# A change to a kernel

A Trainium2 kernel in Tile for eight cores. Each change is traced through the code before it is run; then its result is given, and at the end why.

## The inputs

From the reference program:

~~~python
kernel_name = 'mk_macaron_d1_jaxref_r8_e05bc9'
~~~

The reference program's inputs, by name, type and shape, before any split over the cores:

~~~text
L0_attn_x: bfloat16 [2, 1024, 128]
L0_attn_Wq: bfloat16 [128, 1024]
L0_attn_Wk: bfloat16 [128, 1024]
L0_attn_Wv: bfloat16 [128, 1024]
L0_attn_W_pre_th: bfloat16 [16, 16]
L0_attn_W_post_th: bfloat16 [16, 16]
L0_attn_mem_k: bfloat16 [16, 4, 64]
L0_attn_mem_v: bfloat16 [16, 4, 64]
L0_attn_head_scale_params: bfloat16 [1, 16, 1, 1]
L0_attn_Wg: bfloat16 [128, 1024]
L0_attn_bg: bfloat16 [1024]
L0_attn_Wo: bfloat16 [1024, 128]
L0_ffn_w_gate: bfloat16 [352, 128]
L0_ffn_w_up: bfloat16 [352, 128]
L0_ffn_w_down: bfloat16 [128, 352]
~~~

## The kernel

This version passes the check below. Parts that the changes do not touch are left out, as marked.

~~~python
from statistics import NormalDist
import concourse.bass as bass
import concourse.tile as tile
from concourse import mybir
F32 = mybir.dt.float32
BF = mybir.dt.bfloat16
FP = mybir.dt.float16
I32 = mybir.dt.int32
ALU = mybir.AluOpType
ACT = mybir.ActivationFunctionType
AX = mybir.AxisListType
PSUM = bass.MemoryType.PSUM
KIT = 5
NEG = -30000.0
MAGIC = 1.5 * 2.0 ** 22
RG = 16
ALL = [list(range(8))]
ORDER = [0, 1, 4, 5, 6, 7, 2, 3]
ACTIVE = 3
AGE = 0.15
TARGET = 59.5
def input_shard_spec() -> dict[str, tuple]:
    every = ("core_a", "core_b", "hbm")
    return {"L0_ffn_w_gate": (every, None), "L0_ffn_w_up": (every, None), "L0_ffn_w_down": (every, None)}
def width(rg):
    return 68 + 64 * rg
INF = 1e9
class Clock:
    bufs = {"big": 3, "small": 2}
    def __init__(self):
        self.free = {e: 0.0 for e in "TVAGS"}
        self.ready = {}
        self.rel = {r: [0.0] * n for r, n in self.bufs.items()}
        self.n = {r: 0 for r in self.bufs}
    def alloc(self, ring):
        i = self.n[ring] % self.bufs[ring]
        self.n[ring] += 1
        at, self.rel[ring][i] = self.rel[ring][i], INF
        return (ring, i, at)
    def release(self, h, at):
        self.rel[h[0]][h[1]] = at
    def start(self, eng, reads, rings):
        t = max([self.free[eng]] + [self.ready.get(r, INF if r[0] == "!" else 0.0) for r in reads])
        n = dict(self.n)
        for r in rings:
            t = max(t, self.rel[r][n[r] % self.bufs[r]])
            n[r] += 1
        return t
    def run(self, eng, cost, reads=(), write=None, at=0.0):
        t = max(self.start(eng, reads, ()), at if at < INF else 0.0) + cost
        self.free[eng] = t
        if write is not None:
            self.ready[write] = t + 0.13
        return t + 0.1
class K:
    def __init__(self, tc, ins, out):
        self.tc, self.nc, self.ins, self.out = tc, tc.nc, ins, out
        self.clk = Clock()
    def ptile(self, ring, shape, dtype, name):
        return (self.big if ring == "big" else self.small).tile(shape, dtype, tag=ring, name=name), self.clk.alloc(ring)
    def evac(self, dst, src, w, reads, write, accum=None, at=0.0):
        nc, clk = self.nc, self.clk
        ca, cv = 0.19 + w * 0.000833 + (0.09 if accum is not None else 0), 0.07 + w * 0.00104 + (0.06 if accum is not None else 0)
        if max(clk.free["A"], 0) + ca <= clk.free["V"] + cv:
            if accum is None:
                nc.scalar.copy(dst, src)
            else:
                nc.scalar.activation(dst, src, ACT.Identity, accum_out=accum)
            return clk.run("A", ca, reads, write, at)
        if accum is None:
            nc.vector.tensor_copy(out=dst, in_=src)
        else:
            nc.vector.tensor_scalar(out=dst, in0=src, scalar1=1.0, scalar2=0.0, op0=ALU.mult, op1=ALU.add, accum_out=accum)
        return clk.run("V", cv, reads, write, at)
    def quant(self, pool, x, P, T, out, tag):
        nc, V = self.nc, self.nc.vector
        nb = T // 16
        xb = x.rearrange("p (b k) -> p b k", k=16)
        s = pool.tile([P, nb], F32, name="qs" + tag)
        rs = pool.tile([P, nb], F32, name="qr" + tag)
        v = pool.tile([P, T], F32, name="qv" + tag)
        a = pool.tile([P, T], F32, name="qa" + tag)
        V.tensor_reduce(out=s[:], in_=xb, axis=AX.X, op=ALU.max, apply_absolute_value=True)
        V.tensor_scalar(out=s[:], in0=s[:], scalar1=1.0 / 6.0, scalar2=1e-12, op0=ALU.mult, op1=ALU.max)
        V.reciprocal(out=rs[:], in_=s[:])
        V.scalar_tensor_tensor(out=v[:].rearrange("p (b k) -> p b k", k=16), in0=xb, scalar=1.0 - 2.0 ** -22,
                               in1=rs[:].unsqueeze(2).broadcast_to([P, nb, 16]), op0=ALU.mult, op1=ALU.mult)
        V.tensor_scalar(out=a[:].bitcast(I32), in0=v[:].bitcast(I32), scalar1=0x7F800000, scalar2=None,
                        op0=ALU.bitwise_and)
        V.tensor_scalar(out=a[:], in0=a[:], scalar1=1.0, scalar2=MAGIC, op0=ALU.max, op1=ALU.mult)
        V.tensor_tensor(out=v[:], in0=v[:], in1=a[:], op=ALU.add)
        V.tensor_tensor(out=v[:], in0=v[:], in1=a[:], op=ALU.subtract)
        V.tensor_tensor(out=out.rearrange("p (b k) -> p b k", k=16), in0=v[:].rearrange("p (b k) -> p b k", k=16),
                        in1=s[:].unsqueeze(2).broadcast_to([P, nb, 16]), op=ALU.mult)
    def rsqrt(self, pool, x, P, n, tag):
        V = self.nc.vector
        y = pool.tile([P, n], F32, name="ry" + tag)
        u = pool.tile([P, n], F32, name="ru" + tag)
        V.tensor_scalar(out=y[:].bitcast(I32), in0=x.bitcast(I32), scalar1=-0.5, scalar2=1597463007.0, op0=ALU.mult, op1=ALU.add)
        for _ in range(3):
            V.scalar_tensor_tensor(out=u[:], in0=x, scalar=-0.5, in1=y[:], op0=ALU.mult, op1=ALU.mult)
            V.tensor_tensor(out=u[:], in0=u[:], in1=y[:], op=ALU.mult)
            V.scalar_tensor_tensor(out=y[:], in0=u[:], scalar=1.5, in1=y[:], op0=ALU.add, op1=ALU.mult)
        return y
    def layernorm(self, pool, x, n, out, tag, act):
        nc, V = self.nc, self.nc.vector
        st = pool.tile([128, n, 6], F32, name="st" + tag)
        mv = pool.tile([128, n, 2], F32, name="mv" + tag)
        ve = pool.tile([128, n], F32, name="ve" + tag)
# ... lines 110 to 113 left out
        V.tensor_scalar(out=ve[:], in0=mv[:, :, 1], scalar1=1e-5, scalar2=None, op0=ALU.add)
        if act:
            r = pool.tile([128, n], F32, name="rr" + tag)
# ... lines 117 to 123 left out
    def ffn(self, pool, x, tag, dst, act):
        nc, V, clk = self.nc, self.nc.vector, self.clk
        k = "ffn" + tag
        ln = pool.tile([128, 1, 128], F32, name="ln" + tag)
        self.layernorm(pool, x, 1, ln, tag, act)
        clk.run("V", 2.2, (k,), k)
        yield "V", (k,), ()
        xq = pool.tile([128, 128], F32, name="xq" + tag)
        self.quant(pool, ln[:, 0, :], 128, 128, xq[:], "x" + tag)
        clk.run("V", 2.7, (k,), k)
        yield "T", (k,), ("small",)
        tp, hd = self.ptile("small", [128, 128], F32, "tpx")
        nc.tensor.transpose(tp[:], xq[:], self.idf[:])
        clk.run("T", 0.3, (k,), k)
        xT = pool.tile([128, 128], F32, name="xT" + tag)
        nc.scalar.copy(xT[:], tp[:])
        clk.release(hd, clk.run("A", 0.3, (k,), k))
        yield "T", (k,), ("big",)
        wg, wu = self.fw[:, :, 0:44], self.fw[:, :, 44:88]
        gu, hd = self.ptile("big", [128, 1024], F32, "gu")
        nc.tensor.matmul(gu[:, 0:352], lhsT=xT[:], rhs=wg, start=True, stop=True)
        nc.tensor.matmul(gu[:, 512:864], lhsT=xT[:], rhs=wu, start=True, stop=True)
        clk.run("T", 1.5, (k,), k)
        h = pool.tile([128, 352], F32, name="h" + tag)
        hq = pool.tile([128, 352], F32, name="hq" + tag)
        th = pool.tile([128, 352], F32, name="th" + tag)
        nc.scalar.activation(th[:], gu[:, 0:352], ACT.Tanh, scale=0.5)
        clk.run("A", 0.5, (k,), k)
        yield "V", (k,), ()
        V.scalar_tensor_tensor(out=th[:], in0=th[:], scalar=1.0, in1=gu[:, 0:352], op0=ALU.add, op1=ALU.mult)
        V.scalar_tensor_tensor(out=h[:], in0=th[:], scalar=0.5, in1=gu[:, 512:864], op0=ALU.mult, op1=ALU.mult)
        clk.release(hd, clk.run("V", 1.0, (k,), k))
        self.quant(pool, h[:], 128, 352, hq[:], "h" + tag)
        clk.run("V", 4.0, (k,), k)
        yield "T", (k,), ("small",)
        hp, hd = self.ptile("small", [128, 4, 128], F32, "tph")
        for c in range(4):
            nc.tensor.transpose(hp[0:88, c, :], hq[:, 88 * c:88 * (c + 1)], self.idf[:])
        clk.run("T", 1.0, (k,), k)
        hT = pool.tile([128, 4, 128], F32, name="hT" + tag)
        nc.scalar.copy(hT[0:88], hp[0:88])
        clk.release(hd, clk.run("A", 0.6, (k,), k))
        yield "T", (k,), ("small",)
        dn, hd = self.ptile("small", [128, 128], F32, "dn")
        for c in range(4):
            o = 88 + 32 * (c % 2) + 16 * (c // 2)
            nc.tensor.matmul(dn[:], lhsT=hT[0:88, c, :], rhs=self.fw[0:88, :, o:o + 16], start=(c == 0), stop=(c == 3))
        clk.run("T", 1.0, (k,), k)
        dst(dn)
        clk.release(hd, clk.run("V", 0.3, (k,), k))
    def build(self):
        tc, nc = self.tc, self.nc
        with tc.tile_pool(name="const", bufs=1) as const, \
                tc.tile_pool(name="big", bufs=3, space=PSUM) as self.big, \
                tc.tile_pool(name="small", bufs=2, space=PSUM) as self.small:
            self.const = const
            with tc.tile_pool(name="fr", bufs=1) as self.fr:
                self.loads()
                self.front()
            with tc.tile_pool(name="work", bufs=1, reuse_waits="tile") as self.work:
                self.attention()
    def loads(self):
        tc, nc, ins, const, fr = self.tc, self.nc, self.ins, self.const, self.fr
        V, G = nc.vector, nc.gpsimd
        pid = nc.sync.partition_id()
        xs = ins["L0_attn_x"].rearrange("b (t p c) d -> c b p t d", c=4, p=128)
        self.xi = const.tile([128, 2, 128], BF, name="xi")
        nc.sync.dma_start(out=self.xi[:], in_=xs[bass.ds(pid % 4, 1), bass.ds(pid // 4, 1)].rearrange("o q p t d -> p (o q t) d"))
        self.wraw = fr.tile([128, 304], BF, name="wraw")
        G.memset(self.wraw[:], 0.0)
        nc.scalar.dma_start(out=self.wraw[0:44, 0:128], in_=ins["L0_ffn_w_gate"][:, :])
        nc.scalar.dma_start(out=self.wraw[44:88, 0:128], in_=ins["L0_ffn_w_up"][:, :])
        for h in range(2):
            nc.scalar.dma_start(out=self.wraw[16 * h:16 * h + 16, 128:304], in_=ins["L0_ffn_w_down"][:, 176 * h:176 * h + 176])
        self.W = {}
        for k in ("Wk", "Wq", "Wv", "Wg"):
            self.W[k] = const.tile([128, 1024], BF, name=k)
            nc.sync.dma_start(out=self.W[k][:], in_=ins["L0_attn_" + k][:, :])
        self.wpre = const.tile([16, 16], BF, name="wpre")
        nc.scalar.dma_start(out=self.wpre[:], in_=ins["L0_attn_W_pre_th"][:, :])
        self.wpost = const.tile([16, 16], BF, name="wpost")
        nc.scalar.dma_start(out=self.wpost[:], in_=ins["L0_attn_W_post_th"][:, :])
        self.mk = const.tile([32, 2, 64], BF, name="mk")
# ... lines 207 to 209 left out
        self.mvs = const.tile([4, 16, 64], BF, name="mvs")
        nc.sync.dma_start(out=self.mvs[:], in_=ins["L0_attn_mem_v"].rearrange("h n d -> n h d"))
        self.hs = const.tile([16, 1], BF, name="hs")
        nc.scalar.dma_start(out=self.hs[:], in_=ins["L0_attn_head_scale_params"].rearrange("o h a b -> h (o a b)"))
        self.bg8 = const.tile([8, 128], BF, name="bg8")
        nc.scalar.dma_start(out=self.bg8[:], in_=ins["L0_attn_bg"].rearrange("(c p) -> c p", p=128))
        self.Wo = const.tile([128, 8, 128], BF, name="Wo")
        nc.sync.dma_start(out=self.Wo[:], in_=ins["L0_attn_Wo"].rearrange("(c p) n -> p c n", p=128))
        idf = self.idf = const.tile([128, 128], F32, name="idf")
        G.memset(idf[:], 1.0)
        G.affine_select(out=idf[:], in_=idf[:], compare_op=ALU.is_equal, fill=0.0, base=0, pattern=[[-1, 128]], channel_multiplier=1)
        self.ident = const.tile([128, 128], FP, name="ident")
        G.tensor_copy(out=self.ident[:], in_=idf[:])
        self.identb = const.tile([128, 128], BF, name="identb")
        G.tensor_copy(out=self.identb[:], in_=idf[:])
        self.blk = const.tile([128, 8, 16], BF, name="blk")
        G.memset(self.blk[:], 0.0)
        for g in range(2):
            for ch in range(8):
                G.memset(self.blk[64 * g:64 * g + 64, ch, 2 * ch + g:2 * ch + g + 1], 1.0)
        self.selk = const.tile([64, 16, 64], BF, name="selk")
        G.memset(self.selk[:], 0.0)
        G.tensor_copy(out=self.selk[0:16], in_=idf[0:16, 0:16].unsqueeze(2).broadcast_to([16, 16, 64]))
        G.tensor_copy(out=self.selk[32:48], in_=idf[32:48, 32:48].unsqueeze(2).broadcast_to([16, 16, 64]))
        self.QB = const.tile([128, 8, RG, 2, 16], FP, name="QB")
        G.memset(self.QB[:], 0.0)
        self.hl = [[const.tile([64, 128], BF, name="hl%d%d" % (t, w)) for w in range(2)] for t in range(2)]
# ... lines 237 to 239 left out
    def ffn_weights(self):
        tc, nc, fr, const = self.tc, self.nc, self.fr, self.const
        wq = fr.tile([128, 304], F32, name="wq")
        self.quant(fr, self.wraw[:], 128, 304, wq[:], "w")
        yield
        pay = fr.tile([128, 152], F32, name="pay")
        nc.gpsimd.memset(pay[:], 0.0)
        tp = self.small.tile([128, 152], F32, tag="small", name="tpw")
        nc.tensor.transpose(tp[:, 0:88], wq[0:88, 0:128], self.idf[0:88, 0:88])
        for j in range(2):
            nc.tensor.transpose(tp[0:88, 88 + 32 * j:120 + 32 * j], wq[0:32, 128 + 88 * j:216 + 88 * j], self.idf[0:32, 0:32])
        nc.scalar.copy(pay[:, 0:88], tp[:, 0:88])
        nc.scalar.copy(pay[0:88, 88:152], tp[0:88, 88:152])
        self.fw = const.tile([128, 8, 152], F32, name="fw")
# ... lines 254 to 258 left out
    def consts(self):
        tc, nc, const = self.tc, self.nc, self.const
        V, G = nc.vector, nc.gpsimd
        idf = self.idf
        E = const.tile([128, 16], F32, name="E")
        V.tensor_reduce(out=E[:], in_=idf[:].rearrange("p (g i) -> p i g", i=16), axis=AX.X, op=ALU.add)
        wsc = const.tile([16, 2, 16], F32, name="wsc")
        hsf = const.tile([16, 1], F32, name="hsf")
# ... lines 267 to 269 left out
        sel = const.tile([16, 16, 16], F32, name="sel")
# ... lines 271 to 273 left out
        for which in range(2):
            pt = self.small.tile([16, 16], F32, tag="small", name="pt")
            nc.tensor.matmul(pt[:], lhsT=wsc[:, which, :], rhs=idf[0:16, 0:16], start=True, stop=True)
            wT = const.tile([16, 16], F32, name="wT%d" % which)
            nc.scalar.copy(wT[:], pt[:])
            px = self.small.tile([128, 2, 16], F32, tag="small", name="px")
            for a in range(2):
                nc.tensor.matmul(px[:, a, :], lhsT=sel[:, 8 * a:8 * a + 8, :].rearrange("p g i -> p (g i)"), rhs=wT[:], start=True, stop=True)
            pxs = const.tile([128, 2, 16], F32, name="pxs%d" % which)
            nc.scalar.copy(pxs[:], px[:])
            row = []
            for a in range(2):
                m = const.tile([128, 16, 16], FP, name="mix%d%d" % (which, a))
# ... lines 287 to 291 left out
        s4 = const.tile([128, 1], F32, name="s4")
        iot = const.tile([128, 16], F32, name="iot")
        G.iota(iot[:], pattern=[[4, 16]], base=0, channel_multiplier=0, allow_small_or_imprecise_dtypes=True)
        cv = const.tile([128, 4], F32, name="cv")
        G.iota(cv[:], pattern=[[1, 4]], base=0, channel_multiplier=0, allow_small_or_imprecise_dtypes=True)
        iou = const.tile([128, 64], F32, name="iou")
# ... lines 298 to 300 left out
        junk = const.tile([128, 16], F32, name="junk16")
        V.tensor_tensor(out=junk[:], in0=iot[:], in1=E[:], op=ALU.mult)
        V.tensor_reduce(out=s4[:], in_=junk[:], axis=AX.X, op=ALU.add)
        V.tensor_tensor(out=s4[:], in0=s4[:], in1=cv[:, bass.ds(vpid % 4, 1)], op=ALU.add)
        self.zmask = const.tile([128, 64], FP, name="zmask")
        V.tensor_scalar(out=self.zmask[:], in0=iou[:], scalar1=s4[:], scalar2=NEG, op0=ALU.is_gt, op1=ALU.mult)
        yield
        pb = self.small.tile([128, 8], F32, tag="small", name="pb")
        nc.tensor.matmul(pb[:], lhsT=self.bg8[:], rhs=self.identb[0:8, 0:8], start=True, stop=True)
        self.bgh = const.tile([128, 8], F32, name="bgh")
        nc.scalar.activation(self.bgh[:], pb[:], ACT.Copy, scale=0.5)
        mk = self.mk
        ss = const.tile([32, 2], F32, name="mkss")
        mj = const.tile([32, 64], F32, name="mkj")
        for g in range(2):
            V.scalar_tensor_tensor(out=mj[:], in0=mk[:, g, :], scalar=1.0, in1=mk[:, g, :], op0=ALU.mult, op1=ALU.mult, accum_out=ss[:, g:g + 1])
        V.tensor_scalar(out=ss[:], in0=ss[:], scalar1=1e-24, scalar2=None, op0=ALU.max)
        nc.scalar.activation(ss[:], ss[:], ACT.Sqrt)
        V.reciprocal(out=ss[:], in_=ss[:])
        yield
        mkn = const.tile([32, 128], FP, name="mkn")
        for g in range(2):
            V.tensor_scalar(out=mkn[:, 64 * g:64 * g + 64], in0=mk[:, g, :], scalar1=ss[:, g:g + 1], scalar2=None, op0=ALU.mult)
        pm = self.small.tile([128, 32], FP, tag="small", name="pm")
        nc.tensor.transpose(pm[:], mkn[:], self.ident[0:32, 0:32])
        self.kmem = const.tile([128, 8, 4], FP, name="kmem")
        nc.scalar.copy(self.kmem[:], pm[:].rearrange("p (c n) -> p c n", n=4))
        self.cc = {n: const.tile([128, 32], F32, name="c" + n) for n in ("fix", "inv", "f", "sl", "thr", "ja", "jb")}
        cc = self.cc
        V.tensor_scalar(out=cc["fix"][:], in0=s4[:].broadcast_to([128, 32]), scalar1=-63.0, scalar2=NEG, op0=ALU.add, op1=ALU.mult)
        V.memset(cc["fix"][:, 30:32], 0.0)
        nd = NormalDist()
        for rg in range(RG):
# ... lines 334 to 336 left out
            N = n1 + 32.0
# ... lines 338 to 347 left out
        V.tensor_tensor(out=cc["inv"][:], in0=cc["inv"][:], in1=s4[:].broadcast_to([128, 32]), op=ALU.add)
        V.memset(cc["inv"][:, 30:32], 964.0)
        V.reciprocal(out=cc["inv"][:], in_=cc["inv"][:])
        self.iota8 = const.tile([128, 8], F32, name="iota8")
        G.iota(self.iota8[:], pattern=[[1, 8]], base=0, channel_multiplier=0, allow_small_or_imprecise_dtypes=True)
        yield
    def count_on_act(self, rg, b):
        return b == 1 and rg % 2 == 1
    def normed(self, wname, xT, hl, out, scale):
        nc, V, fr = self.nc, self.nc.vector, self.fr
        clk, k = self.clk, "norm%s%d" % (wname, id(hl))
        yield "T", (k,), ("big", "small")
        ps, hd = self.ptile("big", [128, 8, 128], F32, "pj")
        sq = fr.tile([128, 8, 128], BF, name="sq", bufs=2)
# ... lines 362 to 367 left out
        pss, hds = self.ptile("small", [16, 128], F32, "pss")
# ... lines 369 to 371 left out
        r = fr.tile([16, 128], F32, name="rn", bufs=2)
        V.tensor_scalar(out=r[:], in0=pss[:], scalar1=1e-24, scalar2=None, op0=ALU.max)
# ... lines 374 to 377 left out
        V.reciprocal(out=r[:], in_=r[:])
        V.tensor_copy(out=hl[0:16], in_=r[:])
        V.tensor_tensor(out=hl[32:48], in0=r[:], in1=hl[0:16], op=ALU.subtract)
        clk.run("V", 1.4, (k,), k)
        rb, hdr = self.ptile("big", [128, 8, 128], F32, "pj")
# ... lines 383 to 385 left out
        rbs = fr.tile([128, 8, 128], F32, name="rbs", bufs=2)
# ... lines 387 to 389 left out
        V.tensor_tensor(out=out, in0=ps[:], in1=rbs[:], op=ALU.mult)
        clk.release(hd, clk.run("V", 1.2, (k,), k))
    def allgather(self, out, src):
        tc = self.tc
        with tc.collective(replica_groups=ALL, shared_outs=[out], sems=1) as cc:
            (recv,) = cc.sems
            cc.remote_dma_broadcast_einops(out, src, remote_sem=recv, repeat="R p f -> S p R f")
            cc.wait_inc(recv, 16, acquire=[out])
    def front_half(self, t):
        tc, nc, const, fr = self.tc, self.nc, self.const, self.fr
        V = nc.vector
        tg = "f%d" % t
        x0 = const.tile([128, 1, 128], F32, name="x0" + tg)
        V.tensor_copy(out=x0[:, 0, :], in_=self.xi[:, t, :])
        x1 = const.tile([128, 1, 128], F32, name="x1" + tg)
        self.x1.append(x1)
        def fin(dn):
            V.scalar_tensor_tensor(out=x1[:, 0, :], in0=dn[:], scalar=0.5, in1=x0[:, 0, :], op0=ALU.mult, op1=ALU.add)
        yield from self.ffn(fr, x0, tg, fin, True)
        k, clk = "fh" + tg, self.clk
        ln2 = fr.tile([128, 1, 128], FP, name="ln2" + tg)
# ... lines 411 to 413 left out
        tp, hd = self.ptile("small", [128, 128], FP, "tp2")
        nc.tensor.transpose(tp[:], ln2[:, 0, :], self.ident[:])
        xT = const.tile([128, 128], FP, name="xTo" + tg)
# ... lines 417 to 419 left out
        kn = fr.tile([128, 1024], FP, name="kn" + tg)
        yield from self.normed("Wk", xT[:], self.hl[t][0], kn[:].rearrange("p (c m) -> p c m", c=8), 1.0)
        exk = fr.tile([128, 8, 1024], FP, name="exk")
        self.allgather(exk[:], kn[:])
        exx = fr.tile([128, 8, 128], FP, name="exx" + tg)
        self.allgather(exx[:], xT[:])
        clk.ready["exk" + tg] = clk.free["V"] + 7.5
        qn = fr.tile([128, 8, 128], FP, name="qn")
# ... lines 428 to 433 left out
        pm, hd = self.ptile("small", [128, 2, 8, 4], F32, "prm")
# ... lines 435 to 440 left out
        rm = const.tile([128, 2, 8, 4], FP, name="rawmem%d" % t)
# ... lines 442 to 445 left out
        kz = const.tile([128, 4, 8, 128], FP, name="kz%d" % t)
        V.tensor_copy(out=kz[:].rearrange("p c h m -> p c (h m)"), in_=exk[:, bass.ds(self.vb * 4, 4), :])
        clk.run("V", 1.2, ("exk" + tg,), "!kz%d" % t)
        self.kz.append(kz)
        V.tensor_copy(out=self.XT[:, 4 + 512 * t:4 + 512 * t + 512].rearrange("p (r c i) -> p c r i", c=4, i=16),
                      in_=exx[:, bass.ds(self.vb * 4, 4), :].rearrange("p c (r i) -> p c r i", i=16))
        clk.run("V", 0.5, (), "!XT%d" % t)
    def front(self):
        nc, const = self.nc, self.const
        self.x1, self.xTo, self.rawmem, self.kz = [], [], [], []
        self.XT = const.tile([128, 1028], FP, name="XT")
        nc.gpsimd.memset(self.XT[:, 0:4], 0.0)
        self.v = const.tile([128, 9, 1024], FP, name="v")
# ... lines 459 to 463 left out
        live, step = [half0, cst, self.half1], 0
        while live:
            for g in list(live):
                if g is self.half1 and step < 2:
                    continue
                if next(g, self) is self:
                    live.remove(g)
            step += 1
    def values(self):
        nc, V, const, clk = self.nc, self.nc.vector, self.const, self.clk
        self.gate = const.tile([128, 8, 256], FP, name="gate")
        for jc in range(9):
            n = 128 if jc < 8 else 4
            yield "T", ("!XT0",) + (("!XT1",) if jc >= 4 else ()), ("big",)
            ps, hd = self.ptile("big", [128, 1024], F32, "pv")
            for hh in range(2):
                nc.tensor.matmul(ps[0:n, 512 * hh:512 * hh + 512], lhsT=self.XT[:, 128 * jc:128 * jc + n], rhs=self.W["Wv"][:, 512 * hh:512 * hh + 512], start=True, stop=True)
            clk.run("T", 0.5, (), "v", hd[2])
            clk.release(hd, self.evac(self.v[0:n, jc, :], ps[0:n, :], 1024, ("v",), "!v%d" % jc))
            if jc == 0:
                nc.gpsimd.tensor_copy(out=self.v[0:4, 0, :], in_=self.mvs[:].rearrange("p h d -> p (h d)"))
            if jc not in (3, 8):
                continue
            t = int(jc == 8)
            yield "T", (), ("big",)
            ps, hd = self.ptile("big", [128, 8, 128], F32, "pj")
            for ch in range(8):
                nc.tensor.matmul(ps[:, ch, :], lhsT=self.W["Wg"][:, 128 * ch:128 * ch + 128], rhs=self.xTo[t][:], start=True, stop=True)
            clk.run("T", 0.6, (), "v", hd[2])
            for ch in range(8):
                nc.scalar.activation(self.gate[:, ch, 128 * t:128 * t + 128], ps[:, ch, :], ACT.Tanh, bias=self.bgh[:, ch:ch + 1], scale=0.5)
            clk.release(hd, clk.run("A", 2.4, ("v",), "v"))
            nc.gpsimd.tensor_scalar(out=self.gate[:, :, 128 * t:128 * t + 128], in0=self.gate[:, :, 128 * t:128 * t + 128], scalar1=1.0, scalar2=1.0, op0=ALU.add, op1=ALU.mult)
            clk.run("G", 1.2, ("v",), "!gate%d" % t)
    def raw(self, rg, st):
        nc, work, clk = self.nc, self.work, self.clk
        w = 64 * (rg + 1)
        raws = []
        for a in range(2):
            yield "T", ("!kz%d" % (rg // 8), "!rm%d" % (rg // 8)), ("big",)
            raw = work.tile([128, 1024], FP, name="raw", tag="raw", bufs=5)
            ps, hd = self.ptile("big", [128, 1024], F32, "psr")
            for t in range(1 + (rg >= 8)):
                nz = min(8, rg + 1 - 8 * t)
                for c in range(4):
                    ch = 4 * a + c
                    nc.tensor.matmul(ps[32 * c:32 * c + 32, 512 * t:512 * t + 64 * nz],
                                     lhsT=self.QB[:, ch, rg].rearrange("p g i -> p (g i)"),
                                     rhs=self.kz[t][:, :, ch, 0:16 * nz].rearrange("p c (r i) -> p r c i", i=16),
                                     start=True, stop=True, tile_position=(0, 32 * c))
            key = "raw%d%d" % (rg, a)
            clk.run("T", 0.1 + w * 0.00045, (), key, hd[2])
            clk.release(hd, self.evac(raw[:, 0:w], ps[:, 0:w], w, (key,), key))
            raws.append(raw)
        st["raw"][rg] = raws
    def mixed(self, rg, st):
        nc, V, work, clk = self.nc, self.nc.vector, self.work, self.clk
        w, n1 = width(rg), 64 * rg + 4
        pieces = [(0, min(w, 1024))] + ([(1024, w)] if w > 1024 else [])
        raws, X, S, M = st["raw"].pop(rg), st["X"][rg], st["S"], st["M"]
        col0 = 2 * (rg % 2)
        for b in range(2):
            col = col0 + b
            kx = "X%d%d" % (rg, b)
            yield "T", ("raw%d0" % rg, "raw%d1" % rg), ("big", "small")[:len(pieces)]
            for (p0, p1) in pieces:
                ring = "big" if p0 == 0 else "small"
                ps, hd = self.ptile(ring, [128, 1024 if p0 == 0 else 64], F32, "psm")
                for s0 in range(p0, p1, 512):
                    s1 = min(p1, s0 + 512)
                    z0, z1 = max(s0, n1), s1
                    zone = z1 > z0
                    for a in range(2):
                        lhsT = self.mix[0][a][:, 8 * b:8 * b + 8, :].rearrange("p h i -> p (h i)")
                        f = s0
                        if s0 == 0:
                            f = 4
                            nc.tensor.matmul(ps[:, 0:4], lhsT=lhsT, rhs=self.rawmem[rg // 8][:, a, rg % 8, :], start=(a == 0), stop=False)
                        nc.tensor.matmul(ps[:, f - p0:s1 - p0], lhsT=lhsT, rhs=raws[a][:, f - 4:s1 - 4], start=(a == 0 and s0 > 0),
                                         stop=(a == 1 and not zone))
                    if zone:
                        nc.tensor.matmul(ps[:, z0 - p0:z1 - p0], lhsT=self.ident[:], rhs=self.zmask[:, z0 - n1:z1 - n1], start=False, stop=True)
                clk.run("T", 0.1 + 2 * (p1 - p0) * 0.00042, (), kx, hd[2])
                if p0 == 0:
                    e1 = w if w <= 1024 else n1
                    at = self.evac(X[b][:, 0:e1], ps[:, 0:e1], e1, (kx,), kx, accum=S[:, col:col + 1])
                    if p1 > e1:
                        at = self.evac(X[b][:, e1:p1], ps[:, e1:p1], p1 - e1, (), kx)
                else:
                    at = self.evac(X[b][:, p0:p1], ps[:, 0:p1 - p0], p1 - p0, (), kx)
                clk.release(hd, at)
        for b in range(2):
            kx = "X%d%d" % (rg, b)
            yield "V", (kx,), ()
            junkv = work.tile([128, 1028], FP, name="junkv", bufs=2)
            V.tensor_scalar(out=junkv[:, 0:w], in0=X[b][:, 0:w], scalar1=1.0, scalar2=None, op0=ALU.mult, op1=ALU.max,
                            accum_out=M[:, col0 + b:col0 + b + 1])
            clk.run("V", 0.08 + w * 0.00065, (), "M%d%d" % (rg, b))
    def attention(self):
        tc, nc, const, work, clk = self.tc, self.nc, self.const, self.work, self.clk
        self.x2 = const.tile([128, 2, 128], F32, name="x2")
        with tc.tile_pool(name="att", bufs=1, reuse_waits="tile") as att:
            self.att = att
            self.AT = att.tile([128, 9, 16, 128], FP, name="AT")
            self.og = att.tile([128, 8, 256], FP, name="og")
            self.done, self.ready, self.fins = set(), [], []
            now = max(clk.free.values())
            for e in clk.free:
                clk.free[e] = now
            started = 0
            live = []
            def add(g):
                live.append([g, next(g)])
            add(self.values())
            while live or started < len(ORDER):
                while started < len(ORDER) and started - ACTIVE < 0 or \
                        started < len(ORDER) and all(g in self.done for g in ORDER[:started - ACTIVE + 1]):
                    add(self.chain(ORDER[started]))
                    started += 1
                best = min(range(len(live)), key=lambda i: clk.start(*live[i][1]) + AGE * i)
                if clk.start(*live[best][1]) >= INF:
                    raise RuntimeError("no stream can go on: %s" % [(x[0].__name__, x[1]) for x in live])
# ... lines 586 to 595 left out
    def chain(self, gi):
        nc, V, work = self.nc, self.nc.vector, self.work
        rgs = [2 * gi, 2 * gi + 1]
        st = {"gi": gi, "rgs": rgs, "X": {}, "raw": {}, "P": {}}
        for n in ("S", "M", "t", "acc", "sl", "u", "up", "d", "nM", "Z", "Z2"):
            st[n] = work.tile([128, 4], F32, name="b" + n, bufs=4)
        st["m8"] = work.tile([128, 4, 8], F32, name="bm8", bufs=4)
        st["v8"] = work.tile([128, 4, 8], F32, name="bv8", bufs=4)
        for i, rg in enumerate(rgs):
            st["X"][rg] = [self.att.tile([128, 1028], FP, name="X%d%d" % (i, b), bufs=ACTIVE) for b in range(2)]
        yield from self.raw(rgs[0], st)
        yield from self.raw(rgs[1], st)
        yield from self.mixed(rgs[0], st)
        yield from self.mixed(rgs[1], st)
        yield from self.search(st)
        yield from self.probs(st)
        self.done.add(gi)
        if gi ^ 1 in self.done:
            q = gi // 2
            yield from self.pv(q)
            if all(g in self.done for g in range(4 * (q // 2), 4 * (q // 2) + 4)):
                self.ready.append(q // 2)
    def search(self, st):
        nc, V, G, work, clk = self.nc, self.nc.vector, self.nc.gpsimd, self.work, self.clk
        rgs = st["rgs"]
        c0 = 2 if rgs[0] == 0 else 0
        g0 = 2 * rgs[0]
        cc = {n: self.cc[n][:, g0 + c0:g0 + 4] for n in self.cc}
        S, M, t, acc, sl, u, up, d, nM = (st[n][:, c0:4] for n in ("S", "M", "t", "acc", "sl", "u", "up", "d", "nM"))
        tiles = [(rg, b, 2 * i + b) for i, rg in enumerate(rgs) for b in range(2) if rg > 0]
        kt = "t%d" % st["gi"]
        yield "G", ["M%d%d" % (rg, b) for rg in rgs for b in range(2)], ()
        G.tensor_tensor(out=S, in0=S, in1=cc["fix"], op=ALU.add)
        G.tensor_tensor(out=S, in0=S, in1=cc["inv"], op=ALU.mult)
        G.tensor_tensor(out=S, in0=M, in1=S, op=ALU.subtract)
        G.tensor_tensor(out=d, in0=S, in1=cc["f"], op=ALU.mult)
        G.tensor_tensor(out=t, in0=M, in1=d, op=ALU.add)
        G.tensor_tensor(out=sl, in0=S, in1=cc["sl"], op=ALU.mult)
        clk.run("G", 1.35, (), kt)
        G.tensor_scalar(out=st["nM"][:], in0=st["M"][:], scalar1=-1.0, scalar2=1.0, op0=ALU.mult, op1=ALU.mult)
        clk.run("G", 0.15)
        if rgs[0] == 0:
            for b in range(2):
                neg = work.tile([128, 68], FP, name="neg", bufs=2)
# ... lines 640 to 643 left out
        for k in range(KIT):
            for rg, b, j in tiles:
                w = width(rg)
                X = st["X"][rg][b]
                if self.count_on_act(rg, b):
                    yield "A", (kt,), ()
                    junka = work.tile([128, 1028], FP, name="junka", bufs=1)
                    nc.scalar.activation(junka[:, 0:w], X[:, 0:w], ACT.Sign, bias=st["t"][:, j:j + 1], scale=-1.0, accum_out=st["acc"][:, j:j + 1])
                    clk.run("A", 0.3 + w * 0.000833, (kt,), kt + "a%d" % j)
                else:
                    yield "V", (kt,), ()
                    junkv = work.tile([128, 1028], FP, name="junkv", bufs=2)
                    V.tensor_scalar(out=junkv[:, 0:w], in0=X[:, 0:w], scalar1=st["t"][:, j:j + 1], scalar2=0.0, op0=ALU.is_lt, op1=ALU.add,
                                    accum_out=st["acc"][:, j:j + 1])
                    clk.run("V", 0.08 + w * 0.00065, (kt,), kt + "a%d" % j)
            ka = [kt + "a%d" % j for _, _, j in tiles]
            yield "G", ka, ()
            if k < KIT - 1:
                G.tensor_tensor(out=u, in0=acc, in1=cc["thr"], op=ALU.subtract)
                if k > 0:
                    G.tensor_tensor(out=d, in0=u, in1=up, op=ALU.mult)
                    G.tensor_scalar(out=d, in0=d, scalar1=0.0, scalar2=-0.4, op0=ALU.is_lt, op1=ALU.mult)
                    G.tensor_scalar(out=d, in0=d, scalar1=1.0, scalar2=1.0, op0=ALU.add, op1=ALU.mult)
                    G.tensor_tensor(out=sl, in0=sl, in1=d, op=ALU.mult)
                G.tensor_tensor(out=d, in0=u, in1=sl, op=ALU.mult)
                G.tensor_tensor(out=t, in0=t, in1=d, op=ALU.add)
                u, up = up, u
                clk.run("G", 1.9 if k else 0.8, (), kt)
            else:
                G.tensor_tensor(out=u, in0=acc, in1=cc["ja"], op=ALU.mult)
                G.tensor_tensor(out=u, in0=u, in1=cc["jb"], op=ALU.add)
                clk.run("G", 0.4, (), kt + "u")
        ms, pss = {}, {}
        def mask(x):
            rg, b, j = x
            w = width(rg)
            yield "V", (kt,), ()
            ms[j] = m = work.tile([128, 1028], FP, name="m", bufs=4)
            V.tensor_scalar(out=m[:, 0:w], in0=st["X"][rg][b][:, 0:w], scalar1=st["t"][:, j:j + 1], scalar2=NEG, op0=ALU.is_ge, op1=ALU.mult)
            clk.run("V", 0.07 + w * 0.00033, (kt,), kt + "m%d" % j)
        def add(x):
            rg, b, j = x
            wl = min(width(rg), 1024)
            yield "T", (kt + "m%d" % j,), ("big",)
            pss[j] = ps, hd = self.ptile("big", [128, 1024], F32, "psf")
            for s0 in range(0, wl, 512):
                s1 = min(wl, s0 + 512)
                nc.tensor.matmul(ps[:, s0:s1], lhsT=self.ident[:], rhs=st["X"][rg][b][:, s0:s1], start=True, stop=False)
                nc.tensor.matmul(ps[:, s0:s1], lhsT=self.ident[:], rhs=ms[j][:, s0:s1], start=False, stop=True)
            clk.run("T", 0.1 + wl * 0.00084, (kt + "m%d" % j,), kt + "p%d" % j, hd[2])
        def top(x):
            rg, b, j = x
            w = width(rg)
            yield "V", (kt + "p%d" % j,), ()
            ps, hd = pss[j]
            if w <= 1024:
                V.max(out=st["m8"][:, j, :], in_=ps[:, 0:w])
            else:
                mm = work.tile([128, 12], F32, name="mm", bufs=2)
                V.max(out=mm[:, 0:8], in_=ps[:])
                V.tensor_tensor(out=mm[:, 8:12], in0=st["X"][rg][b][:, 1024:w], in1=ms[j][:, 1024:w], op=ALU.add)
                V.max(out=st["m8"][:, j, :], in_=mm[:])
            clk.release(hd, clk.run("V", 0.07 + w * 0.00104, (kt + "p%d" % j,), kt + "q"))
        n = len(tiles)
        for i in range(n + 2):
            if i < n:
                yield from mask(tiles[i])
            if 0 < i <= n:
                yield from add(tiles[i - 1])
            if i > 1:
                yield from top(tiles[i - 2])
        yield "V", (kt + "q", kt + "u"), ()
        n = 4 - c0
        v8, m8 = st["v8"][:, c0:4, :], st["m8"][:, c0:4, :]
        V.tensor_tensor(out=v8, in0=self.iota8[:].unsqueeze(1).broadcast_to([128, n, 8]), in1=u.unsqueeze(2).broadcast_to([128, n, 8]), op=ALU.is_gt)
        V.scalar_tensor_tensor(out=v8, in0=v8, scalar=1e5, in1=m8, op0=ALU.mult, op1=ALU.add)
        V.tensor_reduce(out=d, in_=v8, axis=AX.X, op=ALU.min)
        V.tensor_tensor(out=t, in0=t, in1=d, op=ALU.min)
        clk.run("V", 0.8, (), kt)
    def probs(self, st):
        nc, V, work, clk = self.nc, self.nc.vector, self.work, self.clk
        rgs = st["rgs"]
        kt = "t%d" % st["gi"]
        tiles = [(rg, a, 2 * i + a) for i, rg in enumerate(rgs) for a in range(2)]
        ms, Ps, Rs = {}, {}, {}
        def mask(x):
            rg, a, j = x
            w = width(rg)
            yield "V", (kt,), ()
            ms[j] = m = work.tile([128, 1028], FP, name="m", bufs=4)
            V.tensor_scalar(out=m[:, 0:w], in0=st["X"][rg][a][:, 0:w], scalar1=st["t"][:, j:j + 1], scalar2=NEG, op0=ALU.is_lt, op1=ALU.mult)
            clk.run("V", 0.07 + w * 0.00033, (kt,), kt + "n%d" % j)
        def expo(x):
            rg, a, j = x
            w = width(rg)
            nch = (w + 127) // 128
            wp = min(128 * nch, 1024) if w <= 1024 else w
            pieces = [(0, min(w, 1024))] + ([(1024, w)] if w > 1024 else [])
            yield "T", (kt + "n%d" % j,), ("big", "small")[:len(pieces)]
            Ps[j] = P = work.tile([128, 1028], FP, name="P", bufs=6)
            if wp > w:
                nc.gpsimd.memset(P[:, w:wp], 0.0)
            X = st["X"][rg][a]
            kp = kt + "e%d" % j
            for pi, (p0, p1) in enumerate(pieces):
                ring = "big" if p0 == 0 else "small"
                ps, hd = self.ptile(ring, [128, 1024 if p0 == 0 else 64], F32, "pse")
                for s0 in range(p0, p1, 512):
                    s1 = min(p1, s0 + 512)
                    nc.tensor.matmul(ps[:, s0 - p0:s1 - p0], lhsT=self.ident[:], rhs=X[:, s0:s1], start=True, stop=False)
                    nc.tensor.matmul(ps[:, s0 - p0:s1 - p0], lhsT=self.ident[:], rhs=ms[j][:, s0:s1], start=False, stop=True)
                clk.run("T", 0.1 + (p1 - p0) * 0.00084, (kt + "n%d" % j,), kp, hd[2])
                nc.scalar.activation(P[:, p0:p1], ps[:, 0:p1 - p0], ACT.Exp, bias=st["nM"][:, j:j + 1], accum_out=st["Z2" if pi else "Z"][:, j:j + 1])
                clk.release(hd, clk.run("A", 0.28 + (p1 - p0) * 0.000833, (kp,), kp))
        def recip(rg):
            j = 2 * (rg % 2)
            yield "V", (kt + "e%d" % j, kt + "e%d" % (j + 1)), ()
            Z = st["Z"][:, j:j + 2]
            if width(rg) > 1024:
                V.tensor_tensor(out=Z, in0=Z, in1=st["Z2"][:, j:j + 2], op=ALU.add)
            V.reciprocal(out=Z, in_=Z)
            clk.run("V", 0.15, (kt + "e%d" % (j + 1),), kt + "z")
            for a in range(2):
                Rs[j + a] = Rz = work.tile([128, 256], FP, name="Rz", bufs=8)
                nc.gpsimd.tensor_scalar(out=Rz[:], in0=self.mix[1][a][:].rearrange("p h i -> p (h i)"), scalar1=st["Z"][:, j + a:j + a + 1], scalar2=1.0, op0=ALU.mult, op1=ALU.mult)
                clk.run("G", 0.4, (kt + "z",), kt + "r%d" % rg)
        def post(rg):
            w = width(rg)
            nch = (w + 127) // 128
            wp = min(128 * nch, 1024) if w <= 1024 else w
            qi = ORDER.index(st["gi"]) // 2
            il = 64 * (qi % 2) + 16 * (rg % 4)
            j0 = 2 * (rg % 2)
            for jc in range(0, nch, 2):
                yield "T", (kt + "r%d" % rg,) + (("!pv%d" % (qi - 2),) if qi > 1 else ()), ("small",)
                ps, hd = self.ptile("small", [128, 2, 256], F32, "psa")
                two = min(2, nch - jc)
                kk = 128
                for q in range(two):
                    c0 = 128 * (jc + q)
                    kk = min(128, wp - c0)
                    for a in range(2):
                        nc.tensor.matmul(ps[0:kk, q, :], lhsT=Ps[j0 + a][:, c0:c0 + kk], rhs=Rs[j0 + a][:], start=(a == 0), stop=(a == 1))
                ka = kt + "at"
                clk.run("T", 0.05 + two * 0.23, (), ka, hd[2])
                clk.release(hd, self.evac(self.AT[0:kk, jc:jc + two, :, il:il + 16], ps[0:kk, 0:two, :].rearrange("p q (h i) -> p q h i", i=16),
                                          256 * two, (ka,), "AT%d" % (qi % 2)))
        for i in range(5):
            if i < 4:
                yield from mask(tiles[i])
            if i > 0:
                yield from expo(tiles[i - 1])
            if i == 3:
                yield from recip(rgs[0])
        yield from post(rgs[0])
        yield from recip(rgs[1])
        yield from post(rgs[1])
    def pv(self, q):
        nc, V, clk = self.nc, self.nc.vector, self.clk
        rgs = range(4 * q, 4 * q + 4)
        qi = ORDER.index(2 * q) // 2
        l0 = 64 * (qi % 2)
        nch = (width(rgs[-1]) + 127) // 128
        ka = "AT%d" % (qi % 2)
        need = ["!v%d" % jc for jc in range(nch)] + [ka]
        yield "T", need, ("small",)
        O, hd = self.ptile("small", [128, 8, 64], F32, "O")
        for h in range(16):
            if h in (4, 8, 12):
                yield "T", need, ()
            hp, half = h // 2, h % 2
            for jc in range(nch):
                f = 16 * [i for i, r in enumerate(rgs) if width(r) > 128 * jc][0]
                K = 128 if jc < 8 else 4
                nc.tensor.matmul(O[64 * half:64 * half + 64, hp, f:64], lhsT=self.v[0:K, jc, 64 * h:64 * h + 64],
                                 rhs=self.AT[0:K, jc, h, l0 + f:l0 + 64], start=(jc == 0), stop=(jc == nch - 1))
            clk.run("T", 0.05 * nch, (ka,), "O%d" % q)
        clk.ready["!pv%d" % qi] = 0.0
        yield "V", ("O%d" % q, "!gate%d" % (q // 2)), ()
        V.tensor_tensor(out=self.og[:, :, 64 * q:64 * q + 64], in0=self.gate[:, :, 64 * q:64 * q + 64], in1=O[:], op=ALU.mult)
        clk.release(hd, clk.run("V", 0.65, (), "og"))
    def finish(self, t):
        tc, nc, work, clk = self.tc, self.nc, self.work, self.clk
        V = nc.vector
        yield "T", ("og",), ("small",)
        y, hd = self.ptile("small", [128, 128], F32, "y")
        for hp in range(8):
            nc.tensor.matmul(y[:], lhsT=self.og[:, hp, 128 * t:128 * t + 128], rhs=self.Wo[:, hp, :], start=(hp == 0), stop=(hp == 7))
        clk.run("T", 0.5, (), "ffne")
        V.scalar_tensor_tensor(out=self.x2[:, t, :], in0=y[:], scalar=0.5, in1=self.x1[t][:, 0, :], op0=ALU.mult, op1=ALU.add)
        clk.release(hd, clk.run("V", 0.3, ("ffne",), "ffne"))
        res = self.const.tile([128, 128], BF, name="res%d" % t)
        def fin(dn):
            V.scalar_tensor_tensor(out=res[:], in0=dn[:], scalar=0.5, in1=self.x2[:, t, :], op0=ALU.mult, op1=ALU.add)
        yield "V", ("ffne",), ()
        yield from self.ffn(work, self.x2[:, t:t + 1, :], "e", fin, len(self.fins) == 1)
        self.fins.append(t)
        ev = self.const.tile([128, 8, 128], BF, name="ev%d" % t)
        self.allgather(ev[:], res[:])
        o = self.out.rearrange("b (t p c) d -> b t p c d", c=4, p=128)
        for b in range(2):
            nc.sync.dma_start(out=o[b, t], in_=ev[:, 4 * b:4 * b + 4, :])
def kernel(tc, ins, outs):
    K(tc, ins, outs[0]).build()
~~~

## The check

Each version is built for the chip and then run in the instruction-level simulator with its race detector on. The run must end, and the outputs must be finite and agree with the reference within bounds. A version can fail by a data race, a semaphore race, a deadlock, NaN or inf, wrong values, a read of memory that it has not written, or a refusal by the build. The simulator fills memory that was never written with NaN and refuses most reads of bytes that still belong to an earlier tile. Tile gives a tile its slot at its first write; tiles of one tag take their slots in the order in which the code first writes them, while other ready work may be reordered; a deadlock over slots is found when the kernel is built.

## Change 1, to the kernel above

~~~diff
--- before.py
+++ after.py
@@ -16,7 +16,7 @@
 RG = 16
 ALL = [list(range(8))]
 ORDER = [0, 1, 4, 5, 6, 7, 2, 3]
-ACTIVE = 3
+ACTIVE = 4
 AGE = 0.15
 TARGET = 59.5
 def input_shard_spec() -> dict[str, tuple]:
@@ -197,7 +197,7 @@
             nc.scalar.dma_start(out=self.wraw[16 * h:16 * h + 16, 128:304], in_=ins["L0_ffn_w_down"][:, 176 * h:176 * h + 176])
         self.W = {}
         for k in ("Wk", "Wq", "Wv", "Wg"):
-            self.W[k] = const.tile([128, 1024], BF, name=k)
+            self.W[k] = (fr if k in ("Wk", "Wq") else const).tile([128, 1024], BF, name=k)
             nc.sync.dma_start(out=self.W[k][:], in_=ins["L0_attn_" + k][:, :])
         self.wpre = const.tile([16, 16], BF, name="wpre")
         nc.scalar.dma_start(out=self.wpre[:], in_=ins["L0_attn_W_pre_th"][:, :])
@@ -227,7 +227,7 @@
         for g in range(2):
             for ch in range(8):
                 G.memset(self.blk[64 * g:64 * g + 64, ch, 2 * ch + g:2 * ch + g + 1], 1.0)
-        self.selk = const.tile([64, 16, 64], BF, name="selk")
+        self.selk = fr.tile([64, 16, 64], BF, name="selk")
         G.memset(self.selk[:], 0.0)
         G.tensor_copy(out=self.selk[0:16], in_=idf[0:16, 0:16].unsqueeze(2).broadcast_to([16, 16, 64]))
         G.tensor_copy(out=self.selk[32:48], in_=idf[32:48, 32:48].unsqueeze(2).broadcast_to([16, 16, 64]))
@@ -838,7 +838,7 @@
         yield "V", ("ffne",), ()
         yield from self.ffn(work, self.x2[:, t:t + 1, :], "e", fin, len(self.fins) == 1)
         self.fins.append(t)
-        ev = self.const.tile([128, 8, 128], BF, name="ev%d" % t)
+        ev = work.tile([128, 8, 128], BF, name="ev%d" % t)
         self.allgather(ev[:], res[:])
         o = self.out.rearrange("b (t p c) d -> b t p c d", c=4, p=128)
         for b in range(2):
~~~

### Trace

1. The hunks in order.
 - `ACTIVE = 3` becomes 4. This sets how many chains `attention` keeps open and the `bufs=ACTIVE` of tags X00, X01, X10, X11 in `att`.
 - `Wk` and `Wq` (2048 B per partition each) move from `const` to `fr`.
 - `selk` (16*64*2 = 2048 B) moves from `const` to `fr`.
 - `ev0` and `ev1` (2048 B each), outputs of the last `allgather`, move from `const` to `work`.

2. Does anything read `Wk`, `Wq` or `selk` after `fr` closes? The printed `attention` code reads `self.W["Wv"]` and `self.W["Wg"]`, in `values`. `Wk` enters through `normed("Wk", ...)` in `front_half`. The `Wq` call and the selector's use are in lines left out of `front_half` and `normed`, which run under `front()`. `while live:` drains half0, cst and half1 before `front` returns. The DMA into `self.W[k]` and the memset and copies into `selk` still precede those reads. No late printed reader exists.

3. Space during attention, 32-byte padded, after the change.
 - `const`, printed tiles: kz 16384, v 18432, QB 8192, fw 4864, Wv and Wg 4096, gate 4096, XT 2080, Wo, mvs and mix 2048 each, and small tiles bring it to about 75840.
 - `work`: raw 10240, junkv 4160, junka 2080, statistics 1408, m8 and v8 1024, neg 320, m 8320, P 12480, Rz 4096, mm 128, ffn "e" about 12100, ev 4096; about 60450.
 - `att`: AT 36864, og 4096, X 4*4*2080 = 33280; 74240.

 The sum is about 210530 against about 208 KiB, the usable size the Trainium skill's SBUF page gives. About 2 KiB remain for tiles in left-out lines, which cannot be counted. The old total was about 2176 B lower, so the moves pay for most of the new X slots. The printed tiles fit. During the front, `const` shrinks by 10 KiB while `fr` gains 6 KiB.

4. Are four chains too many for the statistics tags? They have `bufs=4`. Trips: chains 0, 1, 4, 5 start at once. At `started` = 4, `ORDER[:1]` must be done before gi 6 starts; at 7, `ORDER[:4]` before gi 3. A gi enters `done` after `probs`, the last reader of `st` and X. Slot five therefore always follows a finished owner, and `bufs=4` suffices exactly.

5. Can AT be overwritten early, now that gi 6 may start before gi 1 ends? `post` uses `qi` = 2 for gi 6 and waits for `"!pv0"`, set only after `pv(0)` is emitted. An absent key that begins with `"!"` counts as INF. Tile orders the AT write after those reads. Similarly gi 2 (qi 3) waits for `"!pv1"`, hence for gi 5. That guard closes it.

6. Can the waiting gi 6 starve gi 1 through P, `bufs=6`? It may hold four P tiles, leaving two. gi 1 needs a pair, then `post` frees that pair without a big PSUM slot. Trouble needs gi 6 to write all four first and another chain to take one of the remaining two before gi 1's pair. gi 6 begins only once gi 0 is done, while gi 1 started beside gi 0 and has the lower `AGE * i`. The order is remote but not excluded by a line.

7. Raw, `bufs=5`, is not modelled by `Clock`. Each chain emits four raws before its first `mixed`. A sixth raw leaves its `psr` in a big slot until a `mixed` frees a raw, and `mixed` itself needs a big slot. Three such blocked `psr` tiles among three big slots can close a cycle. That requires two chains each sitting on an unconsumed second pair while a third emits four raws. First trips: `values` wins every T tie at index 0, then chain 0 emits its raws and goes on to `mixed`. A younger chain gets T only while older ones wait on V for `junkv`. Typical overlap is 2 + 4 raws, one blocked `psr`, and the younger chain's `mixed` can still take another big slot. Four chains raise the chance but no printed trip reaches three.

8. m (`bufs=4`), junkv and junka hold data only for a following add or not at all; their release needs no fresh P or raw. X first writes follow `mixed`, and its four slots match the four chains.

9. `ev` in `work` reuses bytes of `fr`, and peers write it. `shared_outs=[out]` declares the output shared, and the same helper already fills `exk`, one slot written for t = 0 and again for t = 1. The pool's allocation is the same program on every core, so addresses agree. `acquire=[out]` precedes the two output DMAs, and distinct names give ev0 and ev1 separate slots. The left-out attention lines decide when `finish` is added; the printed part stays inside `work`.

10. Forecast: no certain fault. The riskiest new access is the peers' write into `ev` on recycled bytes, closed by `shared_outs=[out]` with `wait_inc(recv, 16, acquire=[out])`. Remaining risks are a slot cycle over raw or P, then the thin space margin. A pass is the more likely result.

Verdict before the run: it passes the check (chance of passing: 60 in 100).

### Result

The version deadlocked.

~~~text
concourse.bass_interp.DeadlockException: Deadlock detected!
Tile P_1745 (needed by I-1746, InstMemset from kernel.py::745) is waiting for a slot of tag 'P' (without tag= or offset=, a tile's tag is its name) of pool 'work' (bufs=6); all of that tag's slots are held by P_1465, P_1473, P_1481, P_1498, P_1727, P_1735.
Tile raw_1288 (needed by I-1298, InstTensorCopy from kernel.py::66) is waiting for a slot of tag 'raw' (without tag= or offset=, a tile's tag is its name) of pool 'work' (bufs=5); all of that tag's slots are held by raw_1151, raw_1174, raw_1235, raw_1246, raw_1277.
Tile psm_1326 (needed by I-1327, InstMatmult from kernel.py::541) is waiting for a slot of tag 'big' of pool 'big' (bufs=3); all of that tag's slots are held by psr_1289, psr_1300, psr_1313.
If the tiles on a line above must be live at the same time, raise bufs= for their tag or give some of them another tag.
Core 0, ins I-1309, InstTensorCopy from kernel.py::71 deadlocked waiting for instruction I-1298, InstTensorCopy from kernel.py::66 to start in instruction I-1309
Core 0, ins I-1322, InstTensorCopy from kernel.py::66 deadlocked waiting for instruction I-1309, InstTensorCopy from kernel.py::71 to start in instruction I-1322
Core 0, ins I-1328, InstMatmult from kernel.py::542 deadlocked waiting for instruction I-1327, InstMatmult from kernel.py::541 to start in instruction I-1328
Core 0, ins I-1329, InstMatmult from kernel.py::541 deadlocked waiting for instruction I-1328, InstMatmult from kernel.py::542 to start in instruction I-1329
Core 0, ins I-1329, InstMatmult from kernel.py::541 deadlocked waiting for instruction I-1327, InstMatmult from kernel.py::541 to start in instruction I-1329
Core 0, ins I-1330, InstMatmult from kernel.py::542 deadlocked waiting for instruction I-1298, InstTensorCopy from kernel.py::66 to complete in instruction I-1330
[cut]
~~~

## Trying a fix

Step 7's cycle occurred: five raws held, psr_1289, psr_1300, psr_1313 filling `big`, psm_1326 waiting; `ACTIVE = 4` set it off. P_1745 matches step 6's hazard, perhaps only blocked behind it. The repair gates raw and P pairs by chain position, and shortens holds on `m` and `psf`.

~~~diff
--- before.py
+++ after.py
@@ -499,7 +499,8 @@
         nc, work, clk = self.nc, self.work, self.clk
         w = 64 * (rg + 1)
+        n = 2 * ORDER.index(st["gi"]) + rg % 2
         raws = []
         for a in range(2):
-            yield "T", ("!kz%d" % (rg // 8), "!rm%d" % (rg // 8)), ("big",)
+            yield "T", ("!kz%d" % (rg // 8), "!rm%d" % (rg // 8)) + (("!mx%d" % (n - 2),) if n > 1 else ()), ("big",)
             raw = work.tile([128, 1024], FP, name="raw", tag="raw", bufs=5)
             ps, hd = self.ptile("big", [128, 1024], F32, "psr")
@@ -553,4 +554,5 @@
                     at = self.evac(X[b][:, p0:p1], ps[:, 0:p1 - p0], p1 - p0, (), kx)
                 clk.release(hd, at)
+        clk.ready["!mx%d" % (2 * ORDER.index(st["gi"]) + rg % 2)] = 0.0
         for b in range(2):
             kx = "X%d%d" % (rg, b)
@@ -707,10 +709,10 @@
         n = len(tiles)
         for i in range(n + 2):
+            if i > 1:
+                yield from top(tiles[i - 2])
+            if 0 < i <= n:
+                yield from add(tiles[i - 1])
             if i < n:
                 yield from mask(tiles[i])
-            if 0 < i <= n:
-                yield from add(tiles[i - 1])
-            if i > 1:
-                yield from top(tiles[i - 2])
         yield "V", (kt + "q", kt + "u"), ()
         n = 4 - c0
@@ -730,5 +732,6 @@
             rg, a, j = x
             w = width(rg)
-            yield "V", (kt,), ()
+            n = 2 * ORDER.index(st["gi"]) + rg % 2
+            yield "V", (kt,) + (("!po%d" % (n - 3),) if n > 2 else ()), ()
             ms[j] = m = work.tile([128, 1028], FP, name="m", bufs=4)
             V.tensor_scalar(out=m[:, 0:w], in0=st["X"][rg][a][:, 0:w], scalar1=st["t"][:, j:j + 1], scalar2=NEG, op0=ALU.is_lt, op1=ALU.mult)
@@ -789,9 +792,10 @@
                 clk.release(hd, self.evac(self.AT[0:kk, jc:jc + two, :, il:il + 16], ps[0:kk, 0:two, :].rearrange("p q (h i) -> p q h i", i=16),
                                           256 * two, (ka,), "AT%d" % (qi % 2)))
+            clk.ready["!po%d" % (2 * ORDER.index(st["gi"]) + rg % 2)] = 0.0
         for i in range(5):
+            if i > 0:
+                yield from expo(tiles[i - 1])
             if i < 4:
                 yield from mask(tiles[i])
-            if i > 0:
-                yield from expo(tiles[i - 1])
             if i == 3:
                 yield from recip(rgs[0])
~~~

A raw pair now waits until the pair two places earlier is mixed, so at most four raws are live. A P pair waits for the post three places earlier, so at most six are live. Both gates look only at earlier chains, so they form no cycle. The reordered loops leave each chain one mask awaiting its matmul. No space is added. Left-out lines, the thin space margin and the recycled bytes under `ev` remain the risks. Chance of passing: 77 in 100.

The patched version passed the check.

The run confirms that the patched version passes, though it was not run on a chip. The patch cures the fault for the check. The fixed chain order is stricter than free slots require. The limits of four raws and six `P` tiles hold in the order in which the code writes the tiles. Tile may still write a later raw before an earlier `mixed` has run, and then the fifth raw slot is used. No run tested the P gate or the two reordered loops alone. `Clock.bufs` still does not count `raw`, `P` or `m`.

## Why change 1 failed

The deciding rule is in the code: `raw` has `bufs=5`, but `Clock.bufs` holds only `big` and `small`, so the stream picker never sees that tag fill up, and `chain` emits both `self.raw(...)` calls before any `mixed`. The `P` line is a consequence, since the holders' `pse` tiles stand behind the blocked `psm` in `big`. In the first kernel only a luckier emission order protected the same lines.

On a chip. The build stops while the instructions are being ordered, so no program exists and nothing reaches a chip.

The trace in hindsight. Step 7 found a cycle of three blocked `psr` in three `big` slots, and then dropped it: "no printed trip reaches three". It took "Typical overlap is 2 + 4 raws" without running the picker. Two chains in their raw phase can give 4 + 4 = 8, which is five slots plus three blocked. Two other chains with unconsumed pairs are not required.

Its claim that a younger chain gets T only during `junkv` waits is false: `mixed` also yields on its two raw keys, and `clk.start(*live[i][1]) + AGE * i` lets a younger stream that is ready enough earlier go first.

Step 6 foresaw `P` held four and two and called it remote. `probs` emits `expo` for all four tiles before the first `post`, so each chain can hold four `P` tiles. The patched version keeps that order and admits the pairs by chain position instead, at most three at a time.

Step 8 is false about `m`: its reader needs a `big` slot, which a `pse` can hold while its Exp waits for `P`. The printed `bufs` numbers against `Clock.bufs` showed the unmodelled tags before the run.

To carry over. When a change adds concurrent streams, list every tag with fixed `bufs` that the emission model does not count, and add up what the streams may hold before the step that frees it. If the excess can fill the PSUM ring which that freeing step needs, a priority rule does not close the suspicion.
